# A change to a kernel

A Trainium2 kernel in raw Bass. Each change is traced through the code before it is run; then its result is given, and at the end why.

## The kernel

This version passes the check below. Parts that the changes do not touch are left out, as marked.

~~~python
from contextlib import ExitStack
import concourse.bass as bass
from concourse import mybir
ALU = mybir.AluOpType
ACT = mybir.ActivationFunctionType
AX_X = mybir.AxisListType.X
F32 = mybir.dt.float32
BF16 = mybir.dt.bfloat16
P = 128
CH = 512
TABLES = "natural_log_exp_and_others"
SLOPE = 0.01
# ... lines 13 to 15 left out
CRING = 4
OPEN = 1
ATANH = (1.99999967, 0.66676006, 0.39589371, 0.34226697)
def hybrid_kernel(nc, x, bn_gamma, bn_beta, ln_gamma, ln_beta, W_in, conv_w, conv_b, W_xp, W_dt, b_dt, A_log, Dp,
                  W_out, rotation, entangle, Wq, Wk, Wv, router_w, router_b, expert_w, expert_b, out):
    NB, C, HH, WW = x.shape
    L = HH * WW
    LAYERS, _, E2 = W_in.shape
    E = E2 // 2
    TAPS = conv_w.shape[2]
    R = W_dt.shape[1]
    N = A_log.shape[2]
    NX = router_w.shape[1]
    HALVES = E // P
    NJ = L // CH
    NCH = NB * NJ
    KT = L // P
    SUB = CH // P
    BC = 2 * N
    PARTS = 3
    ROWS = PARTS * BC
    PAIRS = N * HALVES
    GROUP = RING // HALVES
    HIST = TAPS - 1
    FIN = NCH + 1
# ... lines 41 to 43 left out
    with ExitStack() as ctx:
# ... lines 45 to 48 left out
        bank = [ctx.enter_context(nc.psum_tensor(f"bank{i}", [P, CH], F32)) for i in range(8)]
# ... lines 50 to 52 left out
        mean_w = sb("mean_w", [P, P])
# ... lines 54 to 56 left out
        eps_c, one_c, negone_c, two_c, atanh2_c = (cols[:, i:i + 1] for i in range(5))
# ... lines 58 to 72 left out
        S = {n: sem(n) for n in names}
        def chunk(q, n=1):
            return X[:, bass.ds((q + 1) * CH, n * CH)]
        stage_memory = ExitStack()
        def sbs(name, shape, dt=F32):
            return stage_memory.enter_context(nc.sbuf_tensor(name, shape, dt))
        decay = sbs("decay", [P, RING, CH])
        state = sbs("state", [P, RING, CH])
        hc = sbs("hc", [P, HRING, CH])
        csb = sbs("csb", [P, CRING, CH])
        dt_s = sbs("dt_s", [P, 2, HALVES, CH])
        dtx = sbs("dtx", [P, 2, HALVES, CH])
        xm = sbs("xm", [P, HALVES, CH])
        zs = sbs("zs", [P, 2, HALVES, CH])
# ... lines 87 to 99 stand in the diff
        w_z = sbs("w_z", [P, E2])
        cw_rows = decay[:, 0:E * TAPS // CH, :].rearrange("p a c -> p (a c)")
        w_cv = sbs("w_cv", [P, TAPS, E])
        w_xp = sbs("w_xp", [P, HALVES, ROWS + R])
        w_dt = sbs("w_dt", [P, E])
        w_out = sbs("w_out", [P, HALVES, C])
        vec = sbs("vec", [P, 4])
        evec = sbs("evec", [P, 4, HALVES])
        A_s = sbs("A_s", [P, HALVES, N])
        Aexp = sbs("Aexp", [P, HALVES, N])
        stats = sbs("stats", [P, NCH, 6])
        bn = sbs("bn", [P, 8])
        kept = sbs("kept", [P, PAIRS])
        hinit = sbs("hinit", [P, PAIRS])
        conv_b_c = [evec[:, 0, h:h + 1] for h in range(HALVES)]
        dt_b_c = [evec[:, 1, h:h + 1] for h in range(HALVES)]
        D_c = [evec[:, 2, h:h + 1] for h in range(HALVES)]
# ... lines 117 to 126 stand in the diff
                for b in range(NB):
                    sp.dma_start(X[:, (1 + b * NJ) * CH:(1 + (b + 1) * NJ) * CH], x_in[:, b, :]).then_inc(x_loaded[b], 16)
                for n in names:
                    sp.sem_inc(S[n], OPEN)
            @block.gpsimd
            def _(pool):
                pool.memset(ident[:, :], 0.0).then_inc(zeros, 1)
                pool.memset(identb[:, :], 0.0).then_inc(zeros, 1)
                pool.memset(sel[:, :, :], 0.0).then_inc(zeros, 1)
# ... lines 136 to 171 left out
        with nc.Block() as block:
            @block.sync
            def _(sp):
                with sp.Fori(0, LAYERS) as s:
# ... lines 176 to 181 left out
                    sp.dma_start(w_z[:, :], of(W_in, "a c e -> (a c) e")).then_inc(w, 16)
                    sp.dma_start(cw_rows, of(conv_w, "a e k -> a (e k)").to_broadcast([P, E * TAPS])).then_inc(w, 16)
# ... lines 184 to 186 left out
                    for k in range(PARTS):
                        sp.dma_start(w_xp[:, :, k * BC:(k + 1) * BC],
                                     of(W_xp, "a (h p) r -> (a p) h r", p=P)[:, :, R:R + BC]).then_inc(w, 16)
                    sp.dma_start(w_xp[:, :, ROWS:ROWS + R],
                                 of(W_xp, "a (h p) r -> (a p) h r", p=P)[:, :, 0:R]).then_inc(w, 16)
                    sp.dma_start(w_dt[ROWS:ROWS + R, :], of(W_dt, "a r e -> (a r) e")).then_inc(w, 16)
                    sp.dma_start(A_s[:, :, :], of(A_log, "a (h p) n -> (a p) h n", p=P)).then_inc(w, 16)
                    sp.dma_start(w_out[:, :, :], of(W_out, "a (h p) c -> (a p) h c", p=P)).then_inc(w, 16)
            NW = 4 + 1 + 1 + 3 + PARTS + 1 + 1 + 1 + 1
# ... lines 196 to 245 stand in the diff
                        mm(psum_y[h][:, :], D_diag[:, h, :], xm[:, h, :], start=True,
                           stop=False).then_inc(S["skip_done"], 1)
                def gather(t, n):
                    for h in range(HALVES):
                        k = 2 * n + h
                        pe.wait_ge(S["hc_done"], OPEN + RING + t * PAIRS + k + 1)
                        mm(psum_y[h][:, :], ident[:, :], hc[:, k % HRING, :], start=False,
                           stop=n == N - 1).then_inc(S["sum_done"], 1)
# ... lines 254 to 320 stand in the diff
                def affine(tp, q):
                    go(chunk(q), chunk(q), ACT.Identity, bias=bn_shift, scale=bn_scale).then_inc(S["aff_done"], 1)
# ... lines 323 to 335 stand in the diff
                    go(un[:, HIST:HIST + CH], D[:, :], ACT.Identity, bias=vec[:, 3:4],
                       scale=vec[:, 2:3]).then_inc(S["un_ready"], 1)
# ... lines 338 to 362 stand in the diff
                    src = (bank_a, bank_b)[h]
                    go(pa[:, :], src[:, :], ACT.Abs, bias=dt_b_c[h]).then_inc(S[f"sa{h}"], 1)
                    act.wait_ge(S[f"dt_ready{h}"], OPEN + tp)
                    go(pr[:, h, :], src[:, :], ACT.Relu, bias=dt_b_c[h]).then_inc(S[f"sr{h}"], 1)
                    act.wait_ge(S[f"sa{h}"], OPEN + tp + 1)
                    act.wait_ge(S[f"ss{1 - h}"], OPEN + tp + h)
                    go(pz[:, :], pa[:, :], ACT.Exp, scale=-1.0).then_inc(S[f"sz{h}"], 1)
                    act.wait_ge(S[f"sz{h}"], OPEN + tp + 1)
                    go(pa[:, :], pz[:, :], ACT.Ln, bias=two_c).then_inc(S[f"sl{h}"], 1)
                    act.wait_ge(S[f"sl{h}"], OPEN + tp + 1)
# ... lines 373 to 382 stand in the diff
                        act.wait_ge(S["dt_ready1"], OPEN + t + 1)
                    for h in range(HALVES):
                        k = 2 * n + h
                        act.wait_ge(S["h_done"], OPEN + t * PAIRS + k + 1)
                        go(decay[:, k % RING, :], dt_s[:, par, h, :], ACT.Exp,
                           scale=A_s[:, h, n:n + 1]).then_inc(S["da_ready"], 1)
# ... lines 389 to 420 stand in the diff
                    go(Aexp[:, :, :], A_s[:, :, :], ACT.Exp).then_inc(S["a_exp"], 1)
                    act.wait_ge(S["a_exp"], OPEN + s + 1)
                    act.mul(A_s[:, :, :], Aexp[:, :, :], -1.0).then_inc(S["a_ready"], 1)
                    act.mul(evec[:, 3, :], evec[:, 0, :], -1.0).then_inc(S["nb_ready"], 1)
                    act.wait_ge(S["bn_agg"], OPEN + s + 1)
                    go(bn_ln, bn_var, ACT.Ln, bias=eps_c).then_inc(S["bn_lnv"], 1)
                    act.wait_ge(S["bn_lnv"], OPEN + s + 1)
                    go(bn_rs, bn_ln, ACT.Exp, scale=-0.5).then_inc(S["bn_rstd"], 1)
# ... lines 429 to 431 left out
                    affine(t0, 0)
                    affine(t0 + 1, 1)
                    square(t0)
# ... lines 435 to 444 stand in the diff
                    square(t0 + 1)
                    rstd(t0 + 1)
                    normed(t0 + 1)
                    with act.Fori(0, NCH // 2 - 1) as pair:
                        for par in range(2):
                            ssm(s, 2 * pair + par, par, True, True)
                    ssm(s, NCH - 2, 0, True, False)
                    ssm(s, NCH - 1, 1, False, False)
            @block.vector
            def _(dve):
                def leaky(tp, q):
                    dve.wait_ge(S["aff_done"], OPEN + tp + 1)
                    dve.scalar_tensor_tensor(out=chunk(q), in0=chunk(q), scalar=SLOPE, in1=chunk(q), op0=ALU.mult,
                                             op1=ALU.max).then_inc(S["u_ready"], 1)
# ... lines 459 to 485 stand in the diff
                    dve.tensor_tensor(rest[0:BC, :], rest[0:BC, :], p[0:BC, :], ALU.subtract).then_inc(S["s_r2"], 1)
                    dve.wait_ge(S["s_r2"], OPEN + tp + 1)
# ... lines 488 to 497 stand in the diff
                    if n == 0:
                        dve.wait_ge(S["dtx_ready0"], OPEN + t + 1)
# ... lines 500 to 506 stand in the diff
                        k = 2 * n + h
                        dve.wait_ge(S["da_ready"], OPEN + t * PAIRS + k + 1)
# ... lines 509 to 515 stand in the diff
                    dve.wait_ge(S["h_done"], OPEN + RING + t * PAIRS + (g + 1) * RING)
                    dve.tensor_copy(kept[:, g * RING:(g + 1) * RING], state[:, :, CH - 1]).then_inc(S["kept"], 1)
                def start(t, q):
                    dve.wait_ge(S["kept"], OPEN + t * (N // GROUP))
                    dve.tensor_scalar(hinit[:, :], kept[:, :], first[:, bass.ds(q, 1)], None,
                                      ALU.mult).then_inc(S["hinit_done"], 1)
                    dve.wait_ge(S["hinit_done"], OPEN + t + 1)
                def gated(fin, t, par):
                    dve.wait_ge(S["sum_done"], OPEN + HRING + t * PAIRS)
                    dve.wait_ge(S["out_ready"], OPEN + fin - 1)
                    for h in range(HALVES):
                        dve.tensor_tensor(yg[:, h, :], zs[:, par, h, :], psum_y[h][:, :],
                                          ALU.mult).then_inc(S["y_done"], 1)
                def residual(fin, q):
                    dve.wait_ge(S["out_ready"], OPEN + fin)
                    dve.tensor_tensor(chunk(q), chunk(q), bank_a[:, :], ALU.add).then_inc(S["resid_done"], 1)
                def ssm(s, q, par, mid, norm):
                    t = s * NCH + q
                    fin = s * FIN + q + 1
# ... lines 535 to 562 stand in the diff
                        dve.wait_ge(x_loaded[b], 16)
                        dve.wait_ge(S["resid_done"], OPEN + s * FIN)
# ... lines 565 to 567 left out
                    dve.wait_ge(S["bn_stat"], OPEN + (s + 1) * NCH)
                    dve.wait_ge(S["weights_loaded"], OPEN + (s + 1) * 16 * NW)
                    for k in range(TAPS):
                        dve.tensor_tensor(w_cv[:, k, :], w_z[:, 0:E],
                                          cw_rows.rearrange("p (e k) -> p k e", k=TAPS)[:, k, :],
                                          ALU.mult).then_inc(S["folded"], 1)
                    dve.bn_aggr(bn[:, 0:2], stats[:, :, :]).then_inc(S["bn_agg"], 1)
                    for h in range(HALVES):
                        dve.tensor_scalar(D_diag[:, h, :], ident[:, :], D_c[h], None, ALU.mult).then_inc(S["d_diag"], 1)
                    dve.wait_ge(S["bn_rstd"], OPEN + s + 1)
                    dve.tensor_tensor(bn_scale, bn_rs, vec[:, 0:1], ALU.mult).then_inc(S["bn_part"], 1)
                    dve.wait_ge(S["bn_part"], OPEN + 2 * s + 1)
                    dve.tensor_tensor(bn_ms, bn_mean, bn_scale, ALU.mult).then_inc(S["bn_part"], 1)
                    dve.wait_ge(S["bn_part"], OPEN + 2 * s + 2)
                    dve.tensor_tensor(bn_shift, vec[:, 1:2], bn_ms, ALU.subtract).then_inc(S["bn_ready"], 1)
                    leaky(t0, 0)
                    leaky(t0 + 1, 1)
# ... lines 585 to 594 stand in the diff
                    carry(t0 + 1, 1)
                    with dve.Fori(0, NCH // 2 - 1) as pair:
                        for par in range(2):
                            ssm(s, 2 * pair + par, par, True, True)
                    ssm(s, NCH - 2, 0, True, False)
                    ssm(s, NCH - 1, 1, False, False)
                    gated(s * FIN + FIN, t0 + NCH, 1)
                    residual(s * FIN + FIN, NCH - 1)
            @block.gpsimd
            def _(pool):
                TT = pool.tensor_tensor
# ... lines 606 to 622 stand in the diff
                    pool.wait_ge(S["c_copied"], OPEN + t * N + n + 1)
                    for h in range(HALVES):
# ... lines 625 to 627 left out
                        TT(hc[:, k % HRING, :], state[:, k % RING, :], csb[:, n % CRING, :],
                           ALU.mult).then_inc(S["hc_done"], 1)
                def ssm(s, q, par, mid, norm):
# ... lines 631 to 645 stand in the diff
                    for h in range(HALVES):
                        ratio(t0, h)
                        series(t0, h)
                        steps(t0, h, 0)
                    scale_rows(t0 + 1)
                    with pool.Fori(0, NCH // 2 - 1) as pair:
                        for par in range(2):
                            ssm(s, 2 * pair + par, par, True, True)
# ... lines 654 to 671 left out
        D, T1, T2, T3, T4 = (sb(f"at{i}", [P, CH]) for i in range(5))
# ... lines 673 to 714 left out
        with nc.Block() as block:
# ... lines 716 to 723 left out
            def _(pe):
                mm = pe.matmul
                with pe.Fori(0, NB) as b:
                    with pe.Fori(0, NJ) as j:
# ... lines 728 to 735 left out
                        for i in range(SUB):
                            last = mm(bank[3][:, i * P:(i + 1) * P], xn[:, i * P:(i + 1) * P], WvT[:, :], start=True, stop=True)
# ... lines 738 to 741 left out
                        for i in range(SUB):
                            last = mm(bank[2][:, i:i + 1], T2[:, i * P:(i + 1) * P], negone_c, start=True, stop=True)
                        last.then_inc(S["a_k2"], 1)
                    with pe.Fori(0, NJ) as j:
# ... lines 746 to 764 left out
                        for i in range(2):
                            last = mm(bank[4][:, :], ones[:, :], acc[:, i, :], start=i == 0, stop=i == 1)
                        last.then_inc(S["den_ready"], 1)
            @block.scalar
            def _(act):
                go = act.activation
                with act.Fori(0, NB) as b:
# ... lines 772 to 787 left out
                    with act.Fori(0, NJ) as j:
                        c = b * NJ + j
                        act.wait_ge(S["a_k2c"], OPEN + (b + 1) * NJ)
                        for k in range(KT + 1):
                            if k < KT:
                                act.wait_ge(S["qk_ready"], OPEN + c * KT + k + 1)
                                act.wait_ge(S["p_ready"], OPEN + c * KT + max(k - 1, 0))
                                go(e1[:, k % 2, :], bank[k % 3][:, :], ACT.Exp, bias=nk2[:, k:k + 1],
                                   scale=2.0).then_inc(S["e1_done"], 1)
# ... lines 797 to 856 left out
        with nc.Block() as block:
# ... lines 858 to 874 left out
            def _(pe):
                mm = pe.matmul
                pe.wait_ge(S["w_cst"], OPEN + 1 + PARTS)
                with pe.Fori(0, NCH) as c:
# ... lines 879 to 882 left out
                    for i in range(SUB):
                        o = bank[1][:, i * NX:(i + 1) * NX]
                        mm(o, xn[:, i * P:(i + 1) * P], rw[:, :], start=True, stop=False)
                        last = mm(o, ones[0:1, :], rb[:, :], start=False, stop=True)
                    last.then_inc(S["f_log"], 1)
                    pe.wait_ge(S["f_g3"], OPEN + c + 1)
                    for i in range(SUB):
                        last = pe.transpose(bank2b[0:PARTS * NX, i * P:(i + 1) * P],
                                            g3[:, i, :, :].rearrange("p k e -> p (k e)"), identb[:, :])
                    last.then_inc(S["f_tr"], 1)
                    for i in range(SUB):
                        last = pe.transpose(bank[3][0:NX, i * P:(i + 1) * P], v_g[:, i, :], ident[:, :])
# ... lines 895 to 908 left out
            def _(act):
                go = act.activation
# ... lines 911 to 924 left out
            def _(dve):
# ... lines 926 to 928 left out
                with dve.Fori(0, NCH) as c:
# ... lines 930 to 934 left out
                    TT, TR = dve.tensor_tensor, dve.tensor_reduce
# ... lines 936 to 998 left out
~~~

## The check

Each version is built for the chip and then run in the instruction-level simulator with its race detector on. The run must end, and the outputs must be finite and agree with the reference within bounds. A version can fail by a data race, a semaphore race, a deadlock, NaN or inf, wrong values, a read of memory that it has not written, or a refusal by the build. The simulator fills memory that was never written with NaN and refuses most reads of bytes that still belong to an earlier tile. The race detector takes semaphore waits and drains, with what follows from them, as order. Queue order serves between TensorE's matmuls and transposes, except in the row-tile case below; on another engine it does not order a compute instruction's write after an earlier compute instruction's read, whatever the distance. It also counts as data races, when nothing orders them, two engines on one PSUM bank and 32-partition quadrant, reads included; two matmuls from different row tiles of one tiling mode into one bank and quadrant; and two Pool instructions in which different Q7 cores both read or both write the same 16 partitions, the cores being counted from each operand's start partition. A wait on an engine's compute instruction covers its earlier compute instructions. Most reads of SBUF or PSUM bytes last written under another tensor's name are refused, padding included.

## Change 1, to the kernel above

~~~diff
--- before.py
+++ after.py
@@ -87,13 +87,13 @@
         yg = sbs("yg", [P, HALVES, CH])
         bc3 = sbs("bc3", [ROWS, 2, CH], BF16)
         un = sbs("un", [P, HIST + CH])
-        D, L1, L2, L3 = (sbs(f"ln{i}", [P, CH]) for i in range(4))
-        G1, G2 = (sbs(f"sig{i}", [P, CH]) for i in range(2))
+        D, SQ, RS = (sbs(f"ln{i}", [P, CH]) for i in range(3))
+        EG = sbs("sig", [P, CH])
         sg = sbs("sg", [P, HALVES, CH])
         rrow = sbs("rrow", [P, CH])
         rest = rrow[0:2 * BC, :]
-        pa, pz, pw, ps, pq, pp = (sbs(f"sp_{n}", [P, CH]) for n in "azwsqp")
-        pr = sbs("sp_r", [P, HALVES, CH])
+        pa, pz, pw = (sbs(f"sp_{n}", [P, CH]) for n in "azw")
+        ps, pq, pp, pr = (sbs(f"sp_{n}", [P, HALVES, CH]) for n in "sqpr")
         sel = sbs("sel", [ROWS, BC, P], BF16)
         D_diag = sbs("D_diag", [P, HALVES, P])
         first = sbs("first", [P, NCH])
@@ -117,10 +117,9 @@
         nconv_b_c = [evec[:, 3, h:h + 1] for h in range(HALVES)]
         bn_mean, bn_var, bn_ln, bn_rs, bn_scale, bn_ms, bn_shift = (bn[:, i:i + 1] for i in range(7))
         psum_y = bank[0:2]
-        psum_b = bank[2:4]
+        psum_bc = bank[2:4]
         psum_u = bank[4]
-        psum_c = bank[5]
-        bank_a, bank_b = bank[6], bank[7]
+        bank_a, bank_b, bank_c = bank[5:8]
         with nc.Block() as block:
             @block.sync
             def _(sp):
@@ -196,50 +195,62 @@
             @block.tensor
             def _(pe):
                 mm = pe.matmul
-                def mean(tp, q):
+                def mean(tp, q, gates):
                     pe.wait_ge(S["u_ready"], OPEN + tp + 1)
-                    mm(bank_a[:, :], mean_w[:, :], chunk(q), start=True, stop=True).then_inc(S["mean_ready"], 1)
+                    pe.wait_ge(S["zs_ready1"], OPEN + gates)
+                    mm(bank_c[:, :], mean_w[:, :], chunk(q), start=True, stop=True).then_inc(S["mean_ready"], 1)
                 def var(tp):
                     pe.wait_ge(S["sq_ready"], OPEN + tp + 1)
-                    mm(bank_b[:, :], mean_w[:, :], L1[:, :], start=True, stop=True).then_inc(S["var_ready"], 1)
-                def gate(tp, h):
-                    pe.wait_ge(S["un_ready"], OPEN + tp + 1)
-                    mm((bank_a, bank_b)[h][:, :], w_z[:, E + h * P:E + (h + 1) * P], un[:, HIST:HIST + CH],
+                    mm(bank_c[:, :], mean_w[:, :], SQ[:, :], start=True, stop=True).then_inc(S["var_ready"], 1)
+                def gate(tp, h, lns):
+                    if h == 0:
+                        pe.wait_ge(S["xm_ready1"], OPEN + tp + 1)
+                    else:
+                        pe.wait_ge(S["lnv_ready"], OPEN + lns)
+                    mm((bank_b, bank_c)[h][:, :], w_z[:, E + h * P:E + (h + 1) * P], un[:, HIST:HIST + CH],
                        start=True, stop=True).then_inc(S[f"z_ready{h}"], 1)
                 def conv(tp, h, fin):
-                    pe.wait_ge(S[f"zs_ready{1 - h}"], OPEN + tp + 1)
-                    if h == 1:
+                    pe.wait_ge(S["un_ready"], OPEN + tp + 1)
+                    if h == 0:
                         pe.wait_ge(S["resid_done"], OPEN + fin)
+                    else:
+                        pe.wait_ge(S["sr1"], OPEN + tp)
                     for k in range(TAPS):
-                        last = mm((bank_b, bank_a)[h][:, :], w_cv[:, k, h * P:(h + 1) * P], un[:, k:k + CH],
+                        last = mm((bank_a, bank_b)[h][:, :], w_cv[:, k, h * P:(h + 1) * P], un[:, k:k + CH],
                                   start=k == 0, stop=k == TAPS - 1)
                     last.then_inc(S[f"cv_ready{h}"], 1)
                 def dbl(tp):
                     pe.wait_ge(S["xm_ready0"], OPEN + tp + 1)
                     pe.wait_ge(S["xm_ready1"], OPEN + tp + 1)
                     for h in range(HALVES):
-                        last = mm(bank_b[0:ROWS + R, :], w_xp[:, h, :], xm[:, h, :],
+                        last = mm(bank_a[0:ROWS + R, :], w_xp[:, h, :], xm[:, h, :],
                                   start=h == 0, stop=h == HALVES - 1)
                     last.then_inc(S["dbl_ready"], 1)
                 def step(tp, h):
                     pe.wait_ge(S["r_ready"], OPEN + tp + 1)
-                    if h == 1:
+                    if h == 0:
                         pe.wait_ge(S["s_r1"], OPEN + tp + 1)
+                    else:
+                        pe.wait_ge(S["zs_ready0"], OPEN + tp + 1)
                     mm((bank_a, bank_b)[h][:, :], w_dt[ROWS:ROWS + R, h * P:(h + 1) * P], rrow[ROWS:ROWS + R, :],
                        start=True, stop=True).then_inc(S[f"dp_ready{h}"], 1)
-                def finish(fin):
+                def finish(fin, steps):
                     pe.wait_ge(S["y_done"], OPEN + fin * HALVES)
+                    pe.wait_ge(S["sr0"], OPEN + steps)
                     for h in range(HALVES):
                         last = mm(bank_a[:, :], w_out[:, h, :], yg[:, h, :],
                                   start=h == 0, stop=h == HALVES - 1)
                     last.then_inc(S["out_ready"], 1)
-                def spread(t, n, par):
+                def spread_c(t, n, par):
                     if n == 0:
                         pe.wait_ge(S["s_ready"], OPEN + t + 1)
                     pe.wait_ge(S["h_done"], OPEN + RING + t * PAIRS + 2 * n - 2)
-                    mm(psum_b[n % 2][:, :], sel[:, n, :], bc3[:, par, :], start=True, stop=True).then_inc(S["b_ready"], 1)
-                    pe.wait_ge(S["c_copied"], OPEN + t * N + n)
-                    mm(psum_c[:, :], sel[:, N + n, :], bc3[:, par, :], start=True, stop=True).then_inc(S["c_ready"], 1)
+                    mm(psum_bc[n % 2][:, :], sel[:, N + n, :], bc3[:, par, :], start=True,
+                       stop=True).then_inc(S["c_ready"], 1)
+                def spread_b(t, n, par):
+                    pe.wait_ge(S["c_copied"], OPEN + t * N + n + 1)
+                    mm(psum_bc[n % 2][:, :], sel[:, n, :], bc3[:, par, :], start=True,
+                       stop=True).then_inc(S["b_ready"], 1)
                 def skip(fin):
                     pe.wait_ge(S["y_done"], OPEN + fin * HALVES)
                     for h in range(HALVES):
@@ -254,67 +265,72 @@
                 def ssm(s, q, par, mid, norm):
                     t = s * NCH + q
                     fin = s * FIN + q + 1
-                    for n in range(N):
-                        if n + 1 < N:
-                            spread(t, n + 1, par)
+                    for m in range(2, N + 2):
+                        n = m + 1
+                        if n < N:
+                            spread_c(t, n, par)
                         elif mid:
-                            spread(t + 1, 0, 1 - par)
-                        if n == 1:
+                            spread_c(t + 1, n - N, 1 - par)
+                        if m > 2:
+                            gather(t, m - 2)
+                        if n < N:
+                            spread_b(t, n, par)
+                        elif mid:
+                            spread_b(t + 1, n - N, 1 - par)
+                        if m == 2:
                             skip(fin)
-                        if n >= 1:
-                            gather(t, n - 1)
+                            gather(t, 0)
+                            if norm:
+                                mean(t + 2, q + 2, t + 1)
+                        if m == 6:
+                            if mid:
+                                dbl(t + 1)
+                                gate(t + 1, 0, 0)
+                            if norm:
+                                var(t + 2)
                         if mid:
-                            if n == 0:
-                                gate(t + 1, 0)
-                                gate(t + 1, 1)
-                            if n == 4:
-                                conv(t + 1, 0, fin)
-                            if n == 6:
-                                conv(t + 1, 1, fin)
-                            if n == 8:
-                                dbl(t + 1)
-                            if n in (9, 10):
-                                step(t + 1, n - 9)
-                        if n == 3:
-                            if mid:
-                                pe.wait_ge(S["zs_ready0"], OPEN + t + 2)
-                            finish(fin)
-                        if norm:
-                            if n == 12:
-                                pe.wait_ge(S["sr0"], OPEN + t + 2)
-                                mean(t + 2, q + 2)
-                            if n == 13:
-                                pe.wait_ge(S["sr1"], OPEN + t + 2)
-                                var(t + 2)
-                    gather(t, N - 1)
+                            if m == 9:
+                                step(t + 1, 0)
+                                gate(t + 1, 1, t + 2 + norm)
+                            if m == 10:
+                                step(t + 1, 1)
+                        if m == 12:
+                            finish(fin, t + 1 + mid)
+                        if norm and m >= N:
+                            conv(t + 2, m - N, fin)
+                def opening(s):
+                    t0 = s * NCH
+                    mean(t0, 0, t0)
+                    var(t0)
+                    for h in range(HALVES):
+                        conv(t0, h, s * FIN)
+                    dbl(t0)
+                    gate(t0, 0, 0)
+                    gate(t0, 1, t0 + 1)
+                    for h in range(HALVES):
+                        step(t0, h)
+                    mean(t0 + 1, 1, t0 + 1)
+                    var(t0 + 1)
+                    spread_c(t0, 0, 0)
+                    spread_b(t0, 0, 0)
+                    for m in range(2):
+                        spread_c(t0, m + 1, 0)
+                        spread_b(t0, m + 1, 0)
+                        if m == 0:
+                            pe.wait_ge(S["sr0"], OPEN + t0 + 1)
+                        conv(t0 + 1, m, s * FIN)
                 with pe.Fori(0, LAYERS) as s:
                     pe.wait_ge(S["weights_loaded"], OPEN + (s + 1) * 16 * NW)
                     pe.wait_ge(S["folded"], OPEN + (s + 1) * TAPS)
                     pe.wait_ge(S["d_diag"], OPEN + (s + 1) * HALVES)
-                    t0 = s * NCH
-                    mean(t0, 0)
-                    var(t0)
-                    for h in range(HALVES):
-                        gate(t0, h)
-                    for h in range(HALVES):
-                        conv(t0, h, s * FIN)
-                    dbl(t0)
-                    for h in range(HALVES):
-                        step(t0, h)
-                    pe.wait_ge(S["sr0"], OPEN + t0 + 1)
-                    mean(t0 + 1, 1)
-                    pe.wait_ge(S["sr1"], OPEN + t0 + 1)
-                    var(t0 + 1)
-                    spread(t0, 0, 0)
+                    opening(s)
                     with pe.Fori(0, NCH // 2 - 1) as pair:
                         for par in range(2):
                             ssm(s, 2 * pair + par, par, True, True)
                     ssm(s, NCH - 2, 0, True, False)
-                    pe.wait_ge(S["sr0"], OPEN + t0 + NCH)
-                    pe.wait_ge(S["resid_done"], OPEN + s * FIN + NCH - 1)
                     ssm(s, NCH - 1, 1, False, False)
                     pe.wait_ge(S["resid_done"], OPEN + s * FIN + NCH)
-                    finish(s * FIN + FIN)
+                    finish(s * FIN + FIN, s * NCH + NCH)
             @block.scalar
             def _(act):
                 go = act.activation
@@ -323,13 +339,13 @@
                 def square(tp):
                     act.wait_ge(S["d_ready"], OPEN + tp + 1)
                     act.wait_ge(S["var_ready"], OPEN + tp)
-                    go(L1[:, :], D[:, :], ACT.Square).then_inc(S["sq_ready"], 1)
+                    go(SQ[:, :], D[:, :], ACT.Square).then_inc(S["sq_ready"], 1)
                 def rstd(tp):
                     act.wait_ge(S["var_ready"], OPEN + tp + 1)
-                    go(L2[:, :], bank_b[:, :], ACT.Ln, bias=eps_c).then_inc(S["lnv_ready"], 1)
+                    act.wait_ge(S["dn_ready"], OPEN + tp)
+                    go(RS[:, :], bank_c[:, :], ACT.Ln, bias=eps_c).then_inc(S["lnv_ready"], 1)
                     act.wait_ge(S["lnv_ready"], OPEN + tp + 1)
-                    act.wait_ge(S["dn_ready"], OPEN + tp)
-                    go(L3[:, :], L2[:, :], ACT.Exp, scale=-0.5).then_inc(S["rstd_ready"], 1)
+                    go(RS[:, :], RS[:, :], ACT.Exp, scale=-0.5).then_inc(S["rstd_ready"], 1)
                 def normed(tp):
                     act.wait_ge(S["dn_ready"], OPEN + tp + 1)
                     act.wait_ge(S["carry_ready"], OPEN + tp + 1)
@@ -338,25 +354,25 @@
                 def sigmoid(tp, src, h, ready, e, l, g, bias):
                     act.wait_ge(S[ready], OPEN + tp + 1)
                     if bias is None:
-                        go(G1[:, :], src[:, :], ACT.Exp, scale=-1.0).then_inc(S[e], 1)
+                        go(EG[:, :], src[:, :], ACT.Exp, scale=-1.0).then_inc(S[e], 1)
                     else:
-                        go(G1[:, :], src[:, :], ACT.Exp, bias=bias, scale=-1.0).then_inc(S[e], 1)
+                        go(EG[:, :], src[:, :], ACT.Exp, bias=bias, scale=-1.0).then_inc(S[e], 1)
                     act.wait_ge(S[e], OPEN + tp + 1)
-                    go(G2[:, :], G1[:, :], ACT.Ln, bias=one_c).then_inc(S[l], 1)
+                    go(EG[:, :], EG[:, :], ACT.Ln, bias=one_c).then_inc(S[l], 1)
                     act.wait_ge(S[l], OPEN + tp + 1)
-                    go(sg[:, h, :], G2[:, :], ACT.Exp, scale=-1.0).then_inc(S[g], 1)
+                    go(sg[:, h, :], EG[:, :], ACT.Exp, scale=-1.0).then_inc(S[g], 1)
                 def z_sigmoid(tp, h):
-                    act.wait_ge(S[f"xm_ready{h}"], OPEN + tp)
-                    act.wait_ge(S["zg0" if h else "cg1"], OPEN + tp + h)
-                    sigmoid(tp, (bank_a, bank_b)[h], h, f"z_ready{h}", f"ze{h}", f"zl{h}", f"zg{h}", None)
+                    act.wait_ge(S[f"xm_ready{h}"], OPEN + tp + 1)
+                    act.wait_ge(S["zg0" if h else "cg1"], OPEN + tp + 1)
+                    sigmoid(tp, (bank_b, bank_c)[h], h, f"z_ready{h}", f"ze{h}", f"zl{h}", f"zg{h}", None)
                 def x_sigmoid(tp, h):
-                    act.wait_ge(S[f"zs_ready{h}"], OPEN + tp + 1)
-                    act.wait_ge(S["cg0" if h else "zg1"], OPEN + tp + 1)
-                    sigmoid(tp, (bank_b, bank_a)[h], h, f"cv_ready{h}", f"ce{h}", f"cl{h}", f"cg{h}", nconv_b_c[h])
+                    act.wait_ge(S[f"zs_ready{h}"], OPEN + tp)
+                    act.wait_ge(S["cg0" if h else "zg1"], OPEN + tp + h)
+                    sigmoid(tp, (bank_a, bank_b)[h], h, f"cv_ready{h}", f"ce{h}", f"cl{h}", f"cg{h}", nconv_b_c[h])
                 def rows(tp):
                     act.wait_ge(S["dbl_ready"], OPEN + tp + 1)
                     act.wait_ge(S["dp_ready1"], OPEN + tp)
-                    act.copy(rrow[ROWS:ROWS + R, :], bank_b[ROWS:ROWS + R, :]).then_inc(S["r_ready"], 1)
+                    act.copy(rrow[ROWS:ROWS + R, :], bank_a[ROWS:ROWS + R, :]).then_inc(S["r_ready"], 1)
                 def softplus(tp, h):
                     act.wait_ge(S[f"dp_ready{h}"], OPEN + tp + 1)
                     act.wait_ge(S[f"sw{1 - h}"], OPEN + tp + h)
@@ -373,10 +389,10 @@
                     go(pw[:, :], pa[:, :], ACT.Exp, scale=-1.0).then_inc(S[f"sw{h}"], 1)
                 def series(tp, h):
                     act.wait_ge(S[f"ss{h}"], OPEN + tp + 1)
-                    act.wait_ge(S[f"dt_ready{1 - h}"], OPEN + tp + h)
-                    go(pq[:, :], ps[:, :], ACT.Square).then_inc(S[f"sq{h}"], 1)
+                    act.wait_ge(S[f"dt_ready{h}"], OPEN + tp)
+                    go(pq[:, h, :], ps[:, h, :], ACT.Square).then_inc(S[f"sq{h}"], 1)
                     act.wait_ge(S[f"sq{h}"], OPEN + tp + 1)
-                    go(pp[:, :], pq[:, :], ACT.Identity, bias=atanh2_c, scale=ATANH[3]).then_inc(S[f"sp{h}"], 1)
+                    go(pp[:, h, :], pq[:, h, :], ACT.Identity, bias=atanh2_c, scale=ATANH[3]).then_inc(S[f"sp{h}"], 1)
                 def decays(t, n, par):
                     if n == 0:
                         act.wait_ge(S["dt_ready0"], OPEN + t + 1)
@@ -389,32 +405,33 @@
                 def c_copy(t, n):
                     act.wait_ge(S["c_ready"], OPEN + t * N + n + 1)
                     act.wait_ge(S["hc_done"], OPEN + RING + t * PAIRS + 2 * (n - CRING + 1))
-                    act.copy(csb[:, n % CRING, :], psum_c[:, :]).then_inc(S["c_copied"], 1)
+                    act.copy(csb[:, n % CRING, :], psum_bc[n % 2][:, :]).then_inc(S["c_copied"], 1)
                 def ssm(s, q, par, mid, norm):
                     t = s * NCH + q
                     for n in range(N):
                         decays(t, n, par)
                         c_copy(t, n)
+                        if norm:
+                            if n == 0:
+                                affine(t + 2, q + 2)
+                            if n == 5:
+                                square(t + 2)
+                            if n == 8:
+                                rstd(t + 2)
+                            if n == 11:
+                                normed(t + 2)
                         if mid:
-                            if n in (1, 2):
-                                z_sigmoid(t + 1, n - 1)
-                            if n in (5, 7):
-                                x_sigmoid(t + 1, (n - 5) // 2)
-                            if n == 9:
+                            if n in (2, 3):
+                                x_sigmoid(t + 1, n - 2)
+                            if n == 8:
                                 rows(t + 1)
-                            if n in (10, 11):
-                                softplus(t + 1, n - 10)
-                            if n in (12, 14):
-                                series(t + 1, (n - 12) // 2)
-                        if norm:
-                            if n == 10:
-                                affine(t + 2, q + 2)
+                                z_sigmoid(t + 1, 0)
+                            if n in (11, 12):
+                                softplus(t + 1, n - 11)
                             if n == 12:
-                                square(t + 2)
-                            if n == 14:
-                                rstd(t + 2)
-                            if n == 15:
-                                normed(t + 2)
+                                z_sigmoid(t + 1, 1)
+                            if n in (13, 14):
+                                series(t + 1, n - 13)
                 with act.Fori(0, LAYERS) as s:
                     t0 = s * NCH
                     act.wait_ge(S["weights_loaded"], OPEN + (s + 1) * 16 * NW)
@@ -435,10 +452,10 @@
                     rstd(t0)
                     normed(t0)
                     for h in range(HALVES):
-                        z_sigmoid(t0, h)
-                    for h in range(HALVES):
                         x_sigmoid(t0, h)
                     rows(t0)
+                    for h in range(HALVES):
+                        z_sigmoid(t0, h)
                     for h in range(HALVES):
                         softplus(t0, h)
                         series(t0, h)
@@ -459,27 +476,27 @@
                 def centre(tp, q):
                     dve.wait_ge(S["mean_ready"], OPEN + tp + 1)
                     dve.wait_ge(S["un_ready"], OPEN + tp)
-                    dve.tensor_tensor(D[:, :], chunk(q), bank_a[:, :], ALU.subtract).then_inc(S["d_ready"], 1)
+                    dve.tensor_tensor(D[:, :], chunk(q), bank_c[:, :], ALU.subtract).then_inc(S["d_ready"], 1)
                 def carry(tp, q):
-                    dve.wait_ge(S["cv_ready1"], OPEN + tp)
+                    dve.wait_ge(S["z_ready1"], OPEN + tp)
                     dve.tensor_scalar(un[:, 0:HIST], un[:, CH:CH + HIST], first[:, bass.ds(q, 1)], None,
                                       ALU.mult).then_inc(S["carry_ready"], 1)
                 def gate(tp, h, par):
                     dve.wait_ge(S[f"zg{h}"], OPEN + tp + 1)
-                    dve.tensor_tensor(zs[:, par, h, :], sg[:, h, :], (bank_a, bank_b)[h][:, :],
+                    dve.tensor_tensor(zs[:, par, h, :], sg[:, h, :], (bank_b, bank_c)[h][:, :],
                                       ALU.mult).then_inc(S[f"zs_ready{h}"], 1)
                 def silu(tp, h):
                     dve.wait_ge(S[f"cg{h}"], OPEN + tp + 1)
                     dve.wait_ge(S["skip_done"], OPEN + tp * HALVES)
                     dve.wait_ge(S[f"dtx_ready{h}"], OPEN + tp)
-                    dve.scalar_tensor_tensor(out=xm[:, h, :], in0=(bank_b, bank_a)[h][:, :], scalar=conv_b_c[h],
+                    dve.scalar_tensor_tensor(out=xm[:, h, :], in0=(bank_a, bank_b)[h][:, :], scalar=conv_b_c[h],
                                              in1=sg[:, h, :], op0=ALU.add, op1=ALU.mult).then_inc(S[f"xm_ready{h}"], 1)
                 def split(tp, par):
                     dve.wait_ge(S["dbl_ready"], OPEN + tp + 1)
                     p = bc3[:, par, :]
-                    dve.tensor_copy(p, bank_b[0:ROWS, :]).then_inc(S["s_hi"], 1)
+                    dve.tensor_copy(p, bank_a[0:ROWS, :]).then_inc(S["s_hi"], 1)
                     dve.wait_ge(S["s_hi"], OPEN + tp + 1)
-                    dve.tensor_tensor(rest, bank_b[0:2 * BC, :], p[0:2 * BC, :], ALU.subtract).then_inc(S["s_r1"], 1)
+                    dve.tensor_tensor(rest, bank_a[0:2 * BC, :], p[0:2 * BC, :], ALU.subtract).then_inc(S["s_r1"], 1)
                     dve.wait_ge(S["s_r1"], OPEN + tp + 1)
                     dve.tensor_copy(p[0:2 * BC, :], rest).then_inc(S["s_mid"], 1)
                     dve.wait_ge(S["s_mid"], OPEN + tp + 1)
@@ -488,10 +505,10 @@
                     dve.tensor_copy(p[0:BC, :], rest[0:BC, :]).then_inc(S["s_ready"], 1)
                 def series(tp, h):
                     dve.wait_ge(S[f"sm{h}"], OPEN + tp + 1)
-                    dve.scalar_tensor_tensor(out=pp[:, :], in0=pp[:, :], scalar=ATANH[1], in1=pq[:, :], op0=ALU.add,
+                    dve.scalar_tensor_tensor(out=pp[:, h, :], in0=pp[:, h, :], scalar=ATANH[1], in1=pq[:, h, :], op0=ALU.add,
                                              op1=ALU.mult).then_inc(S[f"sn{h}"], 1)
                     dve.wait_ge(S[f"sn{h}"], OPEN + tp + 1)
-                    dve.scalar_tensor_tensor(out=pp[:, :], in0=pp[:, :], scalar=ATANH[0], in1=ps[:, :], op0=ALU.add,
+                    dve.scalar_tensor_tensor(out=pp[:, h, :], in0=pp[:, h, :], scalar=ATANH[0], in1=ps[:, h, :], op0=ALU.add,
                                              op1=ALU.mult).then_inc(S[f"so{h}"], 1)
                 def inputs(t, n, par):
                     dve.wait_ge(S["b_ready"], OPEN + t * N + n + 1)
@@ -500,7 +517,7 @@
                         dve.wait_ge(S["dtx_ready1"], OPEN + t + 1)
                     dve.wait_ge(S["h_done"], OPEN + RING + t * PAIRS + 2 * n - 1)
                     for h in range(HALVES):
-                        dve.tensor_tensor((psum_u, psum_b[n % 2])[h][:, :], dtx[:, par, h, :], psum_b[n % 2][:, :],
+                        dve.tensor_tensor((psum_u, psum_bc[n % 2])[h][:, :], dtx[:, par, h, :], psum_bc[n % 2][:, :],
                                           ALU.mult).then_inc(S["u_done"], 1)
                 def scans(t, n):
                     for h in range(HALVES):
@@ -509,7 +526,7 @@
                         dve.wait_ge(S["u_done"], OPEN + t * PAIRS + k + 1)
                         dve.wait_ge(S["hc_done"], OPEN + t * PAIRS + k + 1)
                         dve.tensor_tensor_scan(state[:, k % RING, :], decay[:, k % RING, :],
-                                               (psum_u, psum_b[n % 2])[h][:, :], hinit[:, k:k + 1], ALU.mult,
+                                               (psum_u, psum_bc[n % 2])[h][:, :], hinit[:, k:k + 1], ALU.mult,
                                                ALU.add).then_inc(S["h_done"], 1)
                 def keep(t, n):
                     g = n // GROUP
@@ -535,28 +552,31 @@
                     start(t, q)
                     for n in range(N):
                         inputs(t, n, par)
-                        if n == 1:
+                        if n == 2:
                             gated(fin, t, 1 - par)
                         scans(t, n)
                         if n % GROUP == GROUP - 1:
                             keep(t, n)
-                        if n == 3:
+                        if norm:
+                            if n == 0:
+                                leaky(t + 2, q + 2)
+                            if n == 4:
+                                centre(t + 2, q + 2)
+                            if n == 10:
+                                carry(t + 2, q + 2)
+                        if mid:
+                            if n in (4, 5):
+                                silu(t + 1, n - 4)
+                            if n == 7:
+                                split(t + 1, 1 - par)
+                            if n == 10:
+                                gate(t + 1, 0, 1 - par)
+                            if n == 13:
+                                gate(t + 1, 1, 1 - par)
+                            if n in (14, 15):
+                                series(t + 1, n - 14)
+                        if n == 14:
                             residual(fin, q - 1)
-                        if mid:
-                            if n in (2, 3):
-                                gate(t + 1, n - 2, 1 - par)
-                            if n in (5, 7):
-                                silu(t + 1, (n - 5) // 2)
-                            if n == 9:
-                                split(t + 1, 1 - par)
-                            if n in (13, 15):
-                                series(t + 1, (n - 13) // 2)
-                        if norm:
-                            if n == 10:
-                                leaky(t + 2, q + 2)
-                            if n == 12:
-                                centre(t + 2, q + 2)
-                                carry(t + 2, q + 2)
                 with dve.Fori(0, LAYERS) as s:
                     t0 = s * NCH
                     for b in range(NB):
@@ -585,10 +605,10 @@
                     centre(t0, 0)
                     carry(t0, 0)
                     for h in range(HALVES):
-                        gate(t0, h, 0)
-                    for h in range(HALVES):
                         silu(t0, h)
                     split(t0, 0)
+                    for h in range(HALVES):
+                        gate(t0, h, 0)
                     for h in range(HALVES):
                         series(t0, h)
                     centre(t0 + 1, 1)
@@ -606,17 +626,17 @@
                 def scale_rows(tp):
                     pool.wait_ge(S["rstd_ready"], OPEN + tp + 1)
                     pool.wait_ge(S["sq_ready"], OPEN + tp + 1)
-                    TT(D[:, :], D[:, :], L3[:, :], ALU.mult).then_inc(S["dn_ready"], 1)
+                    TT(D[:, :], D[:, :], RS[:, :], ALU.mult).then_inc(S["dn_ready"], 1)
                 def ratio(tp, h):
                     pool.wait_ge(S[f"sw{h}"], OPEN + tp + 1)
-                    pool.wait_ge(S[f"so{1 - h}"], OPEN + tp + h)
-                    TT(ps[:, :], pz[:, :], pw[:, :], ALU.mult).then_inc(S[f"ss{h}"], 1)
+                    pool.wait_ge(S[f"so{h}"], OPEN + tp)
+                    TT(ps[:, h, :], pz[:, :], pw[:, :], ALU.mult).then_inc(S[f"ss{h}"], 1)
                 def series(tp, h):
                     pool.wait_ge(S[f"sp{h}"], OPEN + tp + 1)
-                    TT(pp[:, :], pp[:, :], pq[:, :], ALU.mult).then_inc(S[f"sm{h}"], 1)
+                    TT(pp[:, h, :], pp[:, h, :], pq[:, h, :], ALU.mult).then_inc(S[f"sm{h}"], 1)
                 def steps(tp, h, par):
                     pool.wait_ge(S[f"so{h}"], OPEN + tp + 1)
-                    TT(dt_s[:, par, h, :], pp[:, :], pr[:, h, :], ALU.add).then_inc(S[f"dt_ready{h}"], 1)
+                    TT(dt_s[:, par, h, :], pp[:, h, :], pr[:, h, :], ALU.add).then_inc(S[f"dt_ready{h}"], 1)
                     pool.wait_ge(S[f"dt_ready{h}"], OPEN + tp + 1)
                     TT(dtx[:, par, h, :], dt_s[:, par, h, :], xm[:, h, :], ALU.mult).then_inc(S[f"dtx_ready{h}"], 1)
                 def read_out(t, n):
@@ -631,15 +651,15 @@
                     t = s * NCH + q
                     for n in range(N):
                         read_out(t, n)
+                        if norm and n == 9:
+                            scale_rows(t + 2)
                         if mid:
-                            if n in (11, 13):
-                                ratio(t + 1, (n - 11) // 2)
-                            if n in (12, 14):
-                                series(t + 1, (n - 12) // 2)
-                            if n in (13, 15):
-                                steps(t + 1, (n - 13) // 2, 1 - par)
-                        if norm and n == 14:
-                            scale_rows(t + 2)
+                            if n in (11, 12):
+                                ratio(t + 1, n - 11)
+                            if n in (13, 14):
+                                series(t + 1, n - 13)
+                            if n in (14, 15):
+                                steps(t + 1, n - 14, 1 - par)
                 with pool.Fori(0, LAYERS) as s:
                     t0 = s * NCH
                     scale_rows(t0)
~~~

### Trace

1. Hunks in order.
 - Buffers: L1..L3 become SQ and RS, G1/G2 become EG, and ps/pq/pp gain an h axis.
 - Banks: psum_bc = 2,3; psum_u = 4; bank_a/b/c = 5,6,7; psum_c is gone.
 - PE: conv comes before gate. mean, var and gate 1 use bank_c; conv, step and gate 0 use a/b. spread splits into spread_c and spread_b in one bank, three steps ahead. finish moves to m=12, and there is a new opening.
 - Scalar: square, rstd, sigmoid, rows, series, c_copy and the schedule.
 - Vector: bank names, carry's wait, halves of pp/pq/ps, and the schedule.
 - Pool: RS, halves, and the schedule.

2. Space. Six [P,CH] tiles become four (-4 KiB). The softplus set goes from 8 to 3+8=11 slots (+6 KiB). Net is +2 KiB per partition. RING, HRING and X are in left-out lines, so no total can be formed. The PSUM slice `bank[5:8]` unpacks to three.

3. Spread counts. opening issues n=0,1,2. ssm with m=2..17 issues 3..15 at m=2..14, then chunk t+1's 0,1,2 at m=15,16,17. That is N per chunk with N=16, so `c_ready` and `b_ready` indices `t*N+n+1` match. gather issues 0 at m=2 and 1..15 at m=3..17.

4. Can spread_c overwrite bank n%2 while it is live? It waits `h_done >= OPEN+RING+t*PAIRS+2*n-2`, so scans 0..n-2 are complete. Inputs of n-2 precede them on Vector. spread_b then waits `c_copied >= OPEN+t*N+n+1`, so Scalar's read is over. For n=0 of t+1 the value ends at scan 14 of chunk t, the right parity. A csb slot is reused after `hc_done` 2(n-3), which is read_out n-4.

5. bank_c cycle: mean(t+2), centre, var, rstd, gate(t+1,1), sigmoid, gate multiply.
 - mean waits `zs_ready1 >= OPEN+t+1`, the multiply of chunk t.
 - var waits sq_ready, which follows d_ready.
 - gate 1 waits `lnv_ready` at t+3 with norm, the Ln of t+2; without norm it is t+2, the last one issued.
 - opening passes t0, t0+1 and t0+1, each the latest count. No pair is left open.

6. bank_a cycle.
 - conv 0 waits resid_done at fin.
 - dbl waits both xm_ready.
 - step 0 waits r_ready and s_r1, so both readers are past. With ROWS=96, Scalar reads quadrant 3 and Vector quadrants 0-2.
 - finish waits `sr0 >= OPEN+t+2` with mid.
 - In opening, conv(t0+1,0) has its sr0 wait.

 The removed resid_done wait before the last ssm: does finish at q=NCH-1 overwrite what residual of q=NCH-2 reads? finish waits `y_done >= OPEN+fin*HALVES`, met by gated at n=2 of the last chunk. That Vector instruction comes after the residual at n=14 of the chunk before, and a wait on an engine's compute instruction covers its earlier compute instructions. The final finish keeps resid_done.

7. bank_b: conv 1 waits `sr1 >= OPEN+tp`, gate 0 waits xm_ready1, step 1 waits zs_ready0 at tp+1. Each names the last reader. Readers agree with the writers: x_sigmoid and silu use (a,b), z_sigmoid and gate use (b,c), softplus uses (a,b).

8. un. normed(t+2) at n=11 overwrites un. Are gate(t+1) and conv(t+1) done reading? normed waits carry_ready, and carry waits `z_ready1 >= OPEN+t+2`, the gate 1 matmul of t+1. The Trainium skill's TensorE page says matmuls start and complete in program order, so the conv matmuls and gate 0 are done too. carry's own source is final, since conv waited un_ready.

9. Shared scratch.
 - EG: x0 waits zg1 at tp, x1 waits cg0 at tp+1, z0 waits cg1 at tp+1, z1 waits zg0 at tp+1: a closed ring.
 - sg[h]: x waits zs_ready of tp-1, z waits xm_ready of tp.
 - RS: Ln now carries `dn_ready >= OPEN+tp` itself, then Exp waits lnv_ready.
 - ps[h]: ratio waits so{h} at tp, which follows sq.
 - pq[h]/pp[h]: dt_ready{h} at tp, after every reader.
 - pz and pw stay single; softplus waits ss{1-h}.

10. xm and zs. silu(t+1) at n=4,5 waits skip_done 2(t+1), raised by skip at m=2 of chunk t. gate(t+1) writes zs[1-par] at n=10, which gated read at n=2 on the same engine. Is that order only queue order? It waits zg0, after z_ready0, whose matmul follows skip's y_done wait. The order is by semaphore. yg is guarded by out_ready at fin-1.

11. Deadlock, steady chunk. spread_b(m+1) on PE needs Scalar's copy m+1, thus Scalar's body m. So a Scalar body n may only need PE items with m<n.
 - n=2: conv 0 from m=16 before; n=3: conv 1 from m=17 before.
 - n=5: mean, m=2, through centre at n=4.
 - n=8: var, dbl and gate 0, all m=6.
 - n=11: step 0 at m=9, and carry needing gate 1 at m=9.
 - n=12: step 1 at m=10, gate 1 at m=9.

 Vector: split n=7 needs m=6; gate 0 at n=10 needs Scalar n=8; gate 1 at n=13 needs Scalar n=12. PE: step 0 at m=9 needs rows n=8 and split n=7; step 1 at m=10 needs Vector n=10; finish m=12 needs Scalar n=11. Pool: ratio 11,12; series 13,14 after Scalar's 13,14; steps 14,15 after Vector's 14,15. No cycle appears.

12. Chunk border. At m=15, spread_b(t+1,0) needs `c_copied` of t+1, n=0. Scalar's decays there need dt_ready1, so Pool's read_out(15). PE has issued gather 13 by then. The hc ring needs gathers through 15-HRING/2; HRING and Pool's wait are left out. HRING of 4 or more needs at most gather 13; 2 would lock. The initial credit HRING in `OPEN+HRING+t*PAIRS` fixes no value, so nothing printed shows a lock.
 At m=16, conv 0 needs the residual at Vector n=14, which needs finish at m=12. At m=17, spread_c(t+1,2) needs scan 0 of t+1, fed by b_ready from m=15. gated at n=2 then needs gather 15, issued after that spread_c.

13. opening. mean, var, conv 0/1, dbl, gate 0/1, step 0/1, mean, var match Scalar's x, rows, z, softplus and Vector's silu, split, gate. spread_b(0) needs Scalar in its loop, whose prior square, rstd and normed of t0+1 use matmuls already issued. spread_c(2) needs scan 0. Both conv(t0+1) come before Scalar's n=2 and n=3 need them.

14. Operands. psum_bc feeds only one PSUM input per Vector instruction, and Pool touches only SBUF. SQ, RS, EG and the halves are each written before being read.

15. Weighing. No fault follows from the printed lines. The riskiest new access is finish on bank_a in the last chunk with its explicit wait gone, closed by `pe.wait_ge(S["y_done"], OPEN + fin * HALVES)`. What remains is the left-out hc ring size, and the 2 KiB of growth. The forecast is a pass.

Verdict before the run: it passes the check (chance of passing: 82 in 100).

### Result

The version passed the check.

## Why change 1 passed

A near version deadlocked:

~~~text
DeadlockException: Deadlock detected!
simulate(): machine quiescent with 10 timeline(s) still parked — deadlock:
  Core 0: PL waits for DVE, DVE waits for PL.
  The program has branches, so an instruction said to be still to come may never run.
  Core 0: PL is stuck at I-4765 (TensorTensor, kernel.py:633): so0 (Sem178) is 2 and must be >= 3. DVE I-2979 (TensorScalarPtr, kernel.py:511) adds 1 on each pass of its loop, and DVE is stuck in that loop at I-3363; 3 more instructions would add to it.
[cut]
~~~

From that version to this one (the hunks that bear on the fault; 3 others are left out):

~~~diff
--- before.py
+++ after.py
@@ -88,11 +88,11 @@
         bc3 = sbs("bc3", [ROWS, 2, CH], BF16)
         un = sbs("un", [P, HIST + CH])
-        D, L1, L2, L3 = (sbs(f"ln{i}", [P, CH]) for i in range(4))
-        G1, G2 = (sbs(f"sig{i}", [P, CH]) for i in range(2))
+        D, SQ, RS = (sbs(f"ln{i}", [P, CH]) for i in range(3))
+        EG = sbs("sig", [P, CH])
         sg = sbs("sg", [P, HALVES, CH])
         rrow = sbs("rrow", [P, CH])
         rest = rrow[0:2 * BC, :]
-        pa, pz, pw, ps, pq, pp = (sbs(f"sp_{n}", [P, CH]) for n in "azwsqp")
-        pr = sbs("sp_r", [P, HALVES, CH])
+        pa, pz, pw = (sbs(f"sp_{n}", [P, CH]) for n in "azw")
+        ps, pq, pp, pr = (sbs(f"sp_{n}", [P, HALVES, CH]) for n in "sqpr")
         sel = sbs("sel", [ROWS, BC, P], BF16)
         D_diag = sbs("D_diag", [P, HALVES, P])
@@ -390,8 +390,8 @@
                 def series(tp, h):
                     act.wait_ge(S[f"ss{h}"], OPEN + tp + 1)
-                    act.wait_ge(S[f"dt_ready{1 - h}"], OPEN + tp + h)
-                    go(pq[:, :], ps[:, :], ACT.Square).then_inc(S[f"sq{h}"], 1)
+                    act.wait_ge(S[f"dt_ready{h}"], OPEN + tp)
+                    go(pq[:, h, :], ps[:, h, :], ACT.Square).then_inc(S[f"sq{h}"], 1)
                     act.wait_ge(S[f"sq{h}"], OPEN + tp + 1)
-                    go(pp[:, :], pq[:, :], ACT.Identity, bias=atanh2_c, scale=ATANH[3]).then_inc(S[f"sp{h}"], 1)
+                    go(pp[:, h, :], pq[:, h, :], ACT.Identity, bias=atanh2_c, scale=ATANH[3]).then_inc(S[f"sp{h}"], 1)
                 def decays(t, n, par):
                     if n == 0:
@@ -506,8 +506,8 @@
                 def series(tp, h):
                     dve.wait_ge(S[f"sm{h}"], OPEN + tp + 1)
-                    dve.scalar_tensor_tensor(out=pp[:, :], in0=pp[:, :], scalar=ATANH[1], in1=pq[:, :], op0=ALU.add,
+                    dve.scalar_tensor_tensor(out=pp[:, h, :], in0=pp[:, h, :], scalar=ATANH[1], in1=pq[:, h, :], op0=ALU.add,
                                              op1=ALU.mult).then_inc(S[f"sn{h}"], 1)
                     dve.wait_ge(S[f"sn{h}"], OPEN + tp + 1)
-                    dve.scalar_tensor_tensor(out=pp[:, :], in0=pp[:, :], scalar=ATANH[0], in1=ps[:, :], op0=ALU.add,
+                    dve.scalar_tensor_tensor(out=pp[:, h, :], in0=pp[:, h, :], scalar=ATANH[0], in1=ps[:, h, :], op0=ALU.add,
                                              op1=ALU.mult).then_inc(S[f"so{h}"], 1)
                 def inputs(t, n, par):
@@ -627,15 +627,15 @@
                     pool.wait_ge(S["rstd_ready"], OPEN + tp + 1)
                     pool.wait_ge(S["sq_ready"], OPEN + tp + 1)
-                    TT(D[:, :], D[:, :], L3[:, :], ALU.mult).then_inc(S["dn_ready"], 1)
+                    TT(D[:, :], D[:, :], RS[:, :], ALU.mult).then_inc(S["dn_ready"], 1)
                 def ratio(tp, h):
                     pool.wait_ge(S[f"sw{h}"], OPEN + tp + 1)
-                    pool.wait_ge(S[f"so{1 - h}"], OPEN + tp + h)
-                    TT(ps[:, :], pz[:, :], pw[:, :], ALU.mult).then_inc(S[f"ss{h}"], 1)
+                    pool.wait_ge(S[f"so{h}"], OPEN + tp)
+                    TT(ps[:, h, :], pz[:, :], pw[:, :], ALU.mult).then_inc(S[f"ss{h}"], 1)
                 def series(tp, h):
                     pool.wait_ge(S[f"sp{h}"], OPEN + tp + 1)
-                    TT(pp[:, :], pp[:, :], pq[:, :], ALU.mult).then_inc(S[f"sm{h}"], 1)
+                    TT(pp[:, h, :], pp[:, h, :], pq[:, h, :], ALU.mult).then_inc(S[f"sm{h}"], 1)
                 def steps(tp, h, par):
                     pool.wait_ge(S[f"so{h}"], OPEN + tp + 1)
-                    TT(dt_s[:, par, h, :], pp[:, :], pr[:, h, :], ALU.add).then_inc(S[f"dt_ready{h}"], 1)
+                    TT(dt_s[:, par, h, :], pp[:, h, :], pr[:, h, :], ALU.add).then_inc(S[f"dt_ready{h}"], 1)
                     pool.wait_ge(S[f"dt_ready{h}"], OPEN + tp + 1)
                     TT(dtx[:, par, h, :], dt_s[:, par, h, :], xm[:, h, :], ALU.mult).then_inc(S[f"dtx_ready{h}"], 1)
~~~

The easiest place to break is the Pool queue in the steady chunk. It runs `ratio(t + 1, 1)` at n=12 and `series(t + 1, 0)` only at n=13.

With one shared `ps`, `ratio` had to wait for the other half's last reader: `pool.wait_ge(S[f"so{1 - h}"], OPEN + tp + h)`. For h=1 that is `so0 >= OPEN + tp + 1`. `so0` comes from Vector's `series(t + 1, 0)` at n=14, which first waits `sm0`, raised by Pool's own `series` queued behind the stuck ratio. The message fits: Pool stands at a TensorTensor wanting `so0 >= 3` and seeing 2, so tp=1, the first trip. tp=0 passed because the opening runs ratio, series and steps per half.

Here `ps`, `pq` and `pp` have a slice per half, and the wait is `pool.wait_ge(S[f"so{h}"], OPEN + tp)`, a value reached in the previous chunk. Scalar's `dt_ready{h}` wait at `OPEN + tp` protects the `pq` and `pp` slices likewise. The split alone would not lift the wait, and relaxing it over one buffer would let ratio 1 overwrite `ps` before Vector reads it.

The original kernel kept the old wait safely: its Pool ran series at 12 and ratio 1 at 13, with Vector's series at 13. The deciding rule comes from the code, each engine's issue order plus its waits, and the message confirms it.

On a chip. No chip run of this version is shown, and a pass in the simulator leaves that open.

The trace in hindsight. Step 9 reached the deciding line, "ratio waits so{h} at tp", and step 11 placed "ratio 11,12; series 13,14" on Pool. Neither spelled out that the old wait would lock in that order, and step 15 named `finish` on bank_a as the riskiest access instead.

Recounted: 6 to 4 tiles and 8 to 11 slots give +2 KiB; spreads 3..15 then 0..2; `h_done` 2*16-2=30 ends at scan 14.

Step 3's N=16 and step 6's "ROWS=96" are inferred, since the input shapes are not printed. Steps 2 and 12 rested on left-out sizes. The pass settles that the space fits and that the unseen HRING and Pool wait do not lock at the chunk border in the simulator.

To carry over. When a reschedule interleaves two halves that were run one after the other, check each wait guarding their shared scratch: if it needs a result whose producer chain passes through a later instruction of the same queue, it locks, unless that instruction is run first or each half has its own buffer and waits on the previous round.
